# Two transformer layers with attention, routed experts, state space and quantised feed-forward

A Trainium2 kernel in raw Bass, and a series of changes to it. Each change is traced through the code, then its result is given.

The kernel keeps the activations in the SBUF tensor `X` and runs self attention, cross attention, routed experts, a state-space stage, a second cross attention and a feed-forward stage over it, then stores it. In `attention` every engine walks the same list `cfg.plan(i)` in each iteration, and each entry works on batch `b = i + off`. SP loads and stacks operands by DMA, PE fills a two-slot PSUM `ring`, the scores `sT` and the weighted sums `oT`, Activation takes exponentials and evacuates, DVE copies, reduces and normalises, and Pool splits operands and adds the bias. Explicit semaphores order all of this: `w_loaded` and `w_ready` gate the start, `in_ready` covers the inputs, and `filled` and `by` pass ring slots between PE and their readers.

## The inputs

The reference program's inputs, by name, type and shape:

~~~text
x: float32 [16, 256, 128]
ctx_768: float32 [16, 1601, 96]
L0_attn_qkv_w: float32 [384, 128]
L0_attn_out_w: float32 [128, 128]
L0_attn_out_b: float32 [128]
L0_xattn_w_q: float32 [128, 128]
L0_xattn_b_q: float32 [128]
L0_xattn_w_k: float32 [96, 128]
L0_xattn_b_k: float32 [128]
L0_xattn_w_v: float32 [96, 128]
L0_xattn_b_v: float32 [128]
L0_xattn_w_o: float32 [128, 128]
L0_xattn_b_o: float32 [128]
L0_ffn_gate_w: float32 [32, 128]
L0_ffn_e_bias: float32 [32]
L0_ffn_up_w: float32 [32, 64, 128]
L0_ffn_down_w: float32 [32, 128, 64]
L0_ffn_shared_up_w: float32 [256, 128]
L0_ffn_shared_down_w: float32 [128, 256]
L1_attn_A_log: float32 [128, 16]
L1_attn_B_mat: float32 [128, 16]
L1_attn_C_mat: float32 [128, 16]
L1_attn_D_vec: float32 [128]
L1_attn_W_dt: float32 [128, 128]
L1_attn_b_dt: float32 [128]
L1_xattn_Wq: float32 [128, 128]
L1_xattn_bq: float32 [128]
L1_xattn_Wkv: float32 [256, 96]
L1_xattn_bkv: float32 [256]
L1_xattn_Wo: float32 [128, 128]
L1_xattn_bo: float32 [128]
L1_ffn_W_fc: float32 [512, 128]
L1_ffn_b_fc: float32 [512]
L1_ffn_A_fc: float32 [16, 128]
L1_ffn_B_fc: float32 [512, 16]
L1_ffn_W_proj: float32 [128, 512]
L1_ffn_b_proj: float32 [128]
L1_ffn_A_proj: float32 [16, 512]
L1_ffn_B_proj: float32 [128, 16]
~~~

## The kernel

This version passes the check below. Parts that the changes do not touch are left out, as marked.

~~~python
from contextlib import ExitStack
import numpy as np
import concourse.bass as bass
from concourse import mybir
F32 = mybir.dt.float32
BF16 = mybir.dt.bfloat16
ALU = mybir.AluOpType
ACT = mybir.ActivationFunctionType
AX = mybir.AxisListType
P = 128
B, S, D = 16, 256, 128
H, DH = 16, 8
NKV, DC = 1601, 96
QT = S // P
NT = B * QT
EPS = 1e-5
SCALE = 1.0 / float(np.sqrt(np.float32(DH)))
PARTS = 3
PAIRS = H // 2
QUADS = 4
ROWS = P // 2
PASSES = (((0, 0), (0, 1), (1, 0), (1, 1), (0, 2)), ((2, 0), (1, 2), (2, 1), (2, 2)))
SHIFT = len(PASSES[1])
NPROD = PARTS * PARTS
VR = DH + 1
ONES_BF16 = 0x3F803F80
class Attention:
# ... lines 28 to 108 left out
    def ring(self, i):
        return [e for e in self.plan(i) if e[0] in self.reader]
    def count(self, units, who):
        return sum(who is None or self.reader[e[0]] == who for e in units)
    def base(self, i, who):
        return sum(self.count(self.ring(m), who) for m in range(self.first_it, i))
    def read(self, i, op, index, off):
        who = self.reader[op]
        for d in range(0, -4, -1):
            units = self.ring(i + d)
            at = [n for n, e in enumerate(units) if e == (op, index, off - d)]
            if at:
                return self.base(i + d, who) + self.count(units[:at[0] + 1], who)
        raise ValueError((op, index, off))
    def parity(self, i, k):
        return (self.base(i, None) + k) % 2
    def sT_bank(self, b, g):
        return g % 3 if self.cross else (b * self.nb + g) % 3
    def sT_before(self, b, g):
        n = b * self.nb + g
        for m in range(n - 1, -1, -1):
            if self.sT_bank(m // self.nb, m % self.nb) == self.sT_bank(b, g):
                return m + 1 - b * self.nb
        return None
def attention(nc, top, cfg, X, ident_f, ident_b, src_T, wts):
    n = cfg.name
    with ExitStack() as ctx:
        def sb(name, shape, dt):
            return ctx.enter_context(nc.sbuf_tensor(f"{n}_{name}", shape, dt))
        def pb(name, shape, dt):
            return ctx.enter_context(nc.psum_tensor(f"{n}_{name}", shape, dt))
        def sem(name):
            return top.enter_context(nc.semaphore(f"{n}_{name}"))
        NK, NB, UQ, CPS, NPR = cfg.keys, cfg.nb, cfg.uq, cfg.cps, cfg.npr
        NKP = NK + NK % 2
        NCHK = cfg.nch
        KD, KIN = (DC + 1, DC) if cfg.cross else (D, D)
        VB = cfg.qbufs
        wq = sb("wq", [D, D], F32)
        wk = sb("wk", [KD, D], F32)
        wv = sb("wv", [KD, D], F32)
        wo = sb("wo", [D, D], F32)
        bq = sb("bq", [D, 1], F32)
        bo = sb("bo", [P, D], F32)
        xT = sb("xT", [D, S], F32) if cfg.cross else None
        sT_in = [sb(f"in{j}", [KD, NK], F32) for j in range(2)]
        qf = sb("qf", [D, S], F32)
        kf = sb("kf", [D, NK], F32)
        res = sb("res", [D, 512], F32)
        if cfg.cross:
            qparts = sb("qparts", [D, PARTS, S], BF16)
            kparts = sb("kparts", [D, PARTS, NKP], BF16)
            Qs = [sb(f"Q{j}", [P, PAIRS, 2, S], BF16) for j in range(cfg.qbufs)]
            Ks = [sb(f"K{j}", [P, PAIRS, 2, NKP], BF16) for j in range(cfg.kbufs)]
        else:
# ... lines 164 to 167 left out
        V = sb("V", [P, VB, NCHK, H, VR], F32)
# ... lines 169 to 188 left out
        oT = pb("oT", [P, 512], F32)
        w_loaded = sem("w_loaded")
        w_ready = sem("w_ready")
        rows_set = sem("rows_set")
        in_ready = [sem(f"in_ready{j}") for j in range(2)]
        biased = sem("biased")
        filled = sem("filled")
        by = {"dve": sem("ring_dve"), "act": sem("ring_act")}
        split_q = sem("split_q")
        split_k = sem("split_k")
        stacked_q = sem("stacked_q")
        stacked_k = [sem(f"stacked_k{g}") for g in range(cfg.kgroups)]
        max_done = sem("max_done")
        max_split = sem("max_split")
        max_rows = [sem(f"max_rows{g}") for g in range(QUADS)]
        scored = sem("scored")
        exped = sem("exped")
        weighed = sem("weighed")
        o_out = sem("o_out")
        recips = sem("recips")
        ln_dve = sem("ln_dve")
        ln_pool = sem("ln_pool")
        NV = len(cfg.bursts)
        NW = QUADS * NV
        READY = 6 + 2 * (KD - KIN)
        SQ = 4
        SK = 4 * len(cfg.ksplit)
        STK = 16 * NPROD
        LOADED = 16 * (8 if cfg.cross else 6)
        KG = PAIRS // cfg.kgroups
        KP = P // cfg.kgroups
        def rows(c):
            return cfg.chunks[c][1]
        iterations = range(cfg.first_it, cfg.last_it + 1)
        def slot_free(pe, i, k):
            units = cfg.ring(i)[:k]
            for m in range(i - 1, cfg.first_it - 1, -1):
                if len(units) < 2:
                    units = cfg.ring(m) + units
            if len(units) >= 2:
                who = cfg.reader[units[-2][0]]
                pe.wait_ge(by[who], cfg.base(i, who) + cfg.count(cfg.ring(i)[:k], who) - cfg.count(units[-1:], who))
        def split(eng, src, dst, sm, at):
            r = res[:, 0:src.shape[1]]
            ones = one[:, :].broadcast_to([P, src.shape[1]])
            eng.tensor_tensor(dst[0], src, ones, ALU.mult).then_inc(sm, 1)
            eng.wait_ge(sm, at + 1)
            eng.tensor_tensor(r, src, dst[0], ALU.subtract).then_inc(sm, 1)
            eng.wait_ge(sm, at + 2)
            eng.tensor_tensor(dst[1], r, ones, ALU.mult).then_inc(sm, 1)
            eng.wait_ge(sm, at + 3)
            eng.tensor_tensor(dst[2], r, dst[1], ALU.subtract).then_inc(sm, 1)
        def split_step(eng, op, ix, off, i):
            b = i + off
            if op == "SPLIT_Q":
                eng.wait_ge(by["dve"], cfg.read(i, "Q", (0,), off))
                if b > 0:
                    if cfg.cross:
# ... lines 247 to 251 left out
            if op == "SPLIT_K":
                j = ix[0]
                eng.wait_ge(by["dve"], cfg.read(i, "K", (cfg.split_of[j],), off))
                if j == 0:
                    if b > 0:
                        for g in range(cfg.kgroups):
                            eng.wait_ge(stacked_k[g], STK * b)
                    eng.wait_ge(split_q, SQ * (b + 1))
                else:
                    eng.wait_ge(split_k, SK * b + 4 * j)
                s, w = cfg.ksplit[j]
                split(eng, kf[:, s:s + w], [kparts[:, a, s:s + w] for a in range(PARTS)],
                      split_k, SK * b + 4 * j)
        def splitter(b):
            return "dve" if b == 0 else "pool"
        block = ctx.enter_context(nc.Block())
        @block.sync
        def _(sp):
            for dst, w in ((wq, "wq"), (wk, "wk"), (wv, "wv"), (wo, "wo")):
                n_in = wts[w].shape[0] // 16 * 16
                sp.dma_start(dst[0:n_in, :], wts[w][0:n_in]).then_inc(w_loaded, 16)
                if n_in < wts[w].shape[0]:
                    sp.dma_start(dst[n_in:, :], wts[w][n_in:]).then_inc(w_loaded, 16)
            sp.dma_start(bq[:, :], wts["bq"].rearrange("(p o) -> p o", o=1)).then_inc(w_loaded, 16)
            sp.dma_start(bo[:, :], wts["bo"].partition_broadcast(P)).then_inc(w_loaded, 16)
            for i in iterations:
                for op, ix, off in cfg.plan(i):
                    b = i + off
                    if op in ("LOAD_X", "LOAD_C"):
                        if b >= 2:
                            sp.wait_ge(by["dve"], cfg.read(i, "V", (len(cfg.chunk_units) - 1,), off - 2))
                        sp.dma_start(sT_in[b % 2][0:KIN, :], src_T[b]).then_inc(in_ready[b % 2], 16)
                    elif op == "STACK_Q":
                        if b == 0:
                            sp.wait_ge(rows_set, cfg.qbufs)
                        if b >= cfg.qbufs:
                            sp.wait_ge(scored, NB * (b - cfg.qbufs + 1))
                        sp.wait_ge(split_q, SQ * (b + 1))
                        Q = Qs[b % cfg.qbufs]
                        for t, pairs in enumerate(PASSES):
                            for r, (a, _) in enumerate(pairs):
                                sp.dma_start(Q[r:P:DH, :, t, :], qparts[:, a, :]).then_inc(stacked_q, 16)
                    elif op == "STACK_K":
                        g = ix[0]
                        if b == 0:
                            sp.wait_ge(rows_set, cfg.qbufs + cfg.kbufs)
                        if b >= cfg.kbufs and not (cfg.cross and g == 0):
                            sp.wait_ge(scored, NB * (b - cfg.kbufs) + NB // cfg.kgroups * (g + 1))
                        if g == 0:
                            sp.wait_ge(split_k, SK * (b + 1))
                        for t, pairs in enumerate(PASSES):
                            for r, (qa, ka) in enumerate(pairs):
                                if cfg.cross:
                                    sp.dma_start(Ks[0][r:P:DH, g * KG:(g + 1) * KG, t, 0:NK],
                                                 kparts[g * KP:(g + 1) * KP, ka, 0:NK]).then_inc(stacked_k[g], 16)
                                else:
                                    sp.dma_start(stacks[b % cfg.kbufs][r:P:DH, t, :, :, :],
                                                 parts[:, qa:PARTS + ka + 1:PARTS + ka - qa, :])\
                                      .then_inc(stacked_k[0], 16)
                    elif op == "ROWS":
                        g = ix[0]
                        sp.wait_ge(by["act"], cfg.read(i, "MT", (g,), off))
                        sp.dma_start(Qs[b % cfg.qbufs][SHIFT:P:DH, 2 * g:2 * g + 2, 1, :], mst[:, g % 2, :])\
                          .then_inc(max_rows[g], 16)
        @block.gpsimd
        def _(pool):
            pool.memset(half_neg[:, :], -0.5).then_inc(w_ready, 1)
            pool.memset(eps[:, :], EPS).then_inc(w_ready, 1)
            pool.memset(one[:, :], 1.0).then_inc(w_ready, 1)
            pool.memset(mp[:, :, :, :, :, :].rearrange("p b t j d k -> p (b t j d k)"), 0.0).then_inc(w_ready, 1)
            pool.memset(V[:, :, :, :, DH:VR].rearrange("p b c h o -> p (b c h) o"), 1.0).then_inc(w_ready, 1)
            for T, v in [(T, 0) for T in Qs] + [(T, ONES_BF16) for T in Ks]:
                flat = T.rearrange("p a t n -> p (a t n)") if cfg.cross else T.rearrange("p a t n -> p (t a) n")
                pool.memset(flat.bitcast(mybir.dt.uint32), v).then_inc(rows_set, 1)
            pool.wait_ge(w_loaded, LOADED)
            pool.wait_ge(w_ready, READY)
            for i in iterations:
                for op, ix, off in cfg.plan(i):
# ... lines 330 to 332 left out
                    if op == "A" and ix[1] == cfg.max_units - 1:
# ... lines 334 to 343 left out
                        else:
                            pool.wait_ge(by["dve"], cfg.read(i, op, ix, off))
                        if b * QUADS + g >= 2:
                            pool.wait_ge(max_rows[(g + 2) % QUADS], 16 * (b + g // 2))
                        pool.tensor_tensor(dst[0], src, ones, ALU.mult).then_inc(max_split, 1)
                        pool.wait_ge(max_split, 4 * gq + 1)
                        pool.tensor_tensor(left, src, dst[0], ALU.subtract).then_inc(max_split, 1)
                        pool.wait_ge(max_split, 4 * gq + 2)
                        pool.tensor_tensor(dst[1], left, ones, ALU.mult).then_inc(max_split, 1)
                        pool.wait_ge(max_split, 4 * gq + 3)
                        pool.tensor_tensor(dst[2], left, dst[1], ALU.subtract).then_inc(max_split, 1)
                    if op == "BIAS":
                        if cfg.cross:
                            pool.wait_ge(by["act"], cfg.read(i, "XT", (0,), off))
                        xb = X[:, QT * b:QT * (b + 1), :]
                        pool.tensor_tensor(xb, xb, bo[:, :].unsqueeze(1).broadcast_to([P, QT, D]), ALU.add)\
# ... lines 360 to 366 left out
        def _(pe):
            pe.wait_ge(w_loaded, LOADED)
            pe.wait_ge(w_ready, READY)
            for i in iterations:
                k = 0
                for op, ix, off in cfg.plan(i):
                    b = i + off
                    if op in cfg.reader:
                        slot_free(pe, i, k)
                        R = ring[:, cfg.parity(i, k), :]
# ... lines 377 to 381 left out
                    elif op == "Q":
                        if cfg.cross:
                            pe.wait_ge(by["act"], cfg.read(i, "XT", (0,), off))
                        else:
                            pe.wait_ge(in_ready[b % 2], 16 * (b // 2 + 1))
                        pe.matmul(R[:, 0:S], wq[:, :], (xT if cfg.cross else sT_in[b % 2])[:, :],
                                  start=True, stop=True).then_inc(filled, 1)
                    elif op == "K":
                        lo, hi = cfg.key_units[ix[0]]
                        if lo == 0 and cfg.cross:
                            pe.wait_ge(in_ready[b % 2], 16 * (b // 2 + 1))
                        for s in range(lo, hi, 512):
                            w = min(512, hi - s)
# ... lines 395 to 404 left out
                    elif op == "A":
                        g, a = ix
                        Q, K = Qs[b % cfg.qbufs], Ks[b % cfg.kbufs]
# ... lines 408 to 436 left out
                    elif op == "B":
                        g, cp, pk = ix
                        Q, K = Qs[b % cfg.qbufs], Ks[b % cfg.kbufs]
                        u = g * UQ + 4 * cp + 2 * pk
                        pair = 2 * g + pk
                        if cp == 0 and pk == 0:
                            pe.wait_ge(max_rows[g], 16 * (b + 1))
                        before = [x for x in (cfg.sT_before(b, u), cfg.sT_before(b, u + 1)) if x is not None]
                        if before:
                            pe.wait_ge(exped, b * NB + max(before))
                        cs = range(2 * cp, min(2 * cp + 2, NCHK))
                        for c in cs:
                            s, r = cfg.chunks[c]
                            for t in range(2):
                                for j in range(2):
                                    mm = pe.matmul(sT[0:r, cfg.sT_bank(b, u + j), (c % 2) * S:(c % 2 + 1) * S],
                                                   K[ROWS * j:ROWS * (j + 1), pair, t, s:s + r],
                                                   Q[ROWS * j:ROWS * (j + 1), pair, t, :],
                                                   start=(t == 0), stop=(t == 1), skip_group_check=True)
                                    if t == 1 and c == cs[-1]:
                                        mm.then_inc(scored, 1)
                    elif op == "PV":
                        g, n_ = ix
                        gq = b * QUADS + g
                        pe.wait_ge(exped, b * NB + g * UQ + 4 * (cfg.bursts[n_][-1] // 2) + 4)
                        if n_ == 0:
                            if b * QUADS + g > 0:
                                pe.wait_ge(o_out, gq)
                            if g == 0:
                                pe.wait_ge(by["dve"], cfg.read(i, "V", (len(cfg.chunk_units) - 1,), off))
                        for c in cfg.bursts[n_]:
                            r = rows(c)
                            for j in range(4):
                                slot = (g * UQ + 4 * (c // 2) + j) % NPR
                                mm = pe.matmul(oT[32 * j:32 * j + VR, 0:S], V[0:r, b % VB, c, 4 * g + j, :],
                                               Pr[0:r, slot, (c % 2) * S:(c % 2 + 1) * S],
                                               start=(c == 0), stop=(c == NCHK - 1), tile_position=(0, 32 * j),
                                               skip_group_check=True)
                        mm.then_inc(weighed, 1)
                    elif op == "OX":
                        half = ix[0]
                        pe.wait_ge(o_out, b * QUADS + 2 * half + 2)
                        for t in range(QT):
                            for g in range(2):
                                mm = pe.transpose(R[:, (2 * t + g) * P:(2 * t + g + 1) * P],
                                                  OTs[:, 2 * half + g, t * P:(t + 1) * P], ident_f[:, :])
                        mm.then_inc(filled, 1)
                    elif op == "ONT":
                        pe.wait_ge(by["dve"], cfg.read(i, "OX", (1,), off))
                        for t in range(QT):
                            mm = pe.transpose(R[:, t * P:(t + 1) * P], On[:, t, :], ident_f[:, :])
                        mm.then_inc(filled, 1)
                    elif op == "OUT":
                        pe.wait_ge(by["act"], cfg.read(i, "ONT", (0,), off))
                        for t in range(QT):
                            mm = pe.matmul(R[:, t * D:(t + 1) * D], OnT[:, t * P:(t + 1) * P], wo[:, :],
# ... lines 493 to 495 left out
        def _(act):
            act.wait_ge(w_ready, READY)
            for i in iterations:
                k = 0
                for op, ix, off in cfg.plan(i):
                    b = i + off
                    if op in cfg.reader:
                        R = ring[:, cfg.parity(i, k), :]
                        if cfg.reader[op] == "act":
                            act.wait_ge(filled, cfg.base(i, None) + k + 1)
                        k += 1
                    if op == "XT":
                        act.activation(xT[:, :], R[:, 0:S], ACT.Copy).then_inc(by["act"], 1)
                    elif op == "MT":
                        g = ix[0]
                        if b * QUADS + g >= 2:
                            act.wait_ge(max_rows[(g + 2) % QUADS], 16 * (b + g // 2))
                        act.activation(mst[:, g % 2, :], R[0:4 * DH, 0:P].bitcast(BF16), ACT.Copy)\
                           .then_inc(by["act"], 1)
                    elif op == "B":
                        g, cp, pk = ix
                        for j in range(2):
                            u = g * UQ + 4 * cp + 2 * pk + j
                            act.wait_ge(scored, b * NB + u + 1)
                            if b * NB + u >= NPR:
                                was = (u - NPR) % NB
                                last = min(was % UQ // 4 * 2 + 1, NCHK - 1)
                                done = was // UQ * NV + 1 + [last in cs for cs in cfg.bursts].index(True)
                                act.wait_ge(weighed, b * NW + done - (NW if u < NPR else 0))
                            nc_ = min(2, NCHK - 2 * cp)
                            r = rows(2 * cp)
                            act.activation(Pr[0:r, u % NPR, 0:nc_ * S], sT[0:r, cfg.sT_bank(b, u), 0:nc_ * S],
                                           ACT.Exp).then_inc(exped, 1)
                    elif op == "EV":
                        g = ix[0]
                        gq = b * QUADS + g
                        act.wait_ge(weighed, (gq + 1) * NV)
                        if b > 0:
                            act.wait_ge(by["dve"], cfg.read(i, "OX", (g // 2,), off - 1))
                        act.activation(OTs[:, g, :], oT[:, 0:S], ACT.Copy).then_inc(o_out, 1)
                    elif op == "ONT":
                        act.activation(OnT[:, :], R[:, 0:S], ACT.Copy).then_inc(by["act"], 1)
        @block.vector
        def _(dve):
            dve.memset(oT[:, :], 0.0).then_inc(w_ready, 1)
            if cfg.cross:
                for T in sT_in:
                    dve.memset(T[KIN:KD, :], 1.0).then_inc(w_ready, 1)
            dve.wait_ge(w_ready, READY)
            for i in iterations:
                k = 0
                for op, ix, off in cfg.plan(i):
                    b = i + off
                    if op in cfg.reader:
                        R = ring[:, cfg.parity(i, k), :]
                        if cfg.reader[op] == "dve":
                            dve.wait_ge(filled, cfg.base(i, None) + k + 1)
                        k += 1
                    if op in ("SPLIT_Q", "SPLIT_K") and splitter(b) == "dve":
                        split_step(dve, op, ix, off, i)
                    if op == "K":
                        lo, hi = cfg.key_units[ix[0]]
                        if lo == 0 and b > 0:
                            dve.wait_ge(split_k, SK * b)
                        dve.tensor_copy(kf[:, lo:hi], R[:, 0:hi - lo]).then_inc(by["dve"], 1)
                    elif op == "Q":
                        if b > 0:
                            dve.wait_ge(split_q, SQ * b)
                        dve.tensor_scalar(qf[:, :], R[:, 0:S], bq[:, 0:1], SCALE, ALU.add, ALU.mult)\
                           .then_inc(by["dve"], 1)
                    elif op == "V":
                        lo, hi = cfg.chunk_units[ix[0]]
# ... lines 568 to 573 left out
                        if full < hi:
                            r = rows(full)
                            last = dve.tensor_copy(
                                V[0:r, b % VB, full, :, 0:DH],
                                R[0:r, (full - lo) * D:(full - lo + 1) * D].rearrange("p (h d) -> p h d", d=DH))
                        last.then_inc(by["dve"], 1)
                    elif op == "A":
                        g, a = ix
# ... lines 582 to 584 left out
                        if cfg.cross:
                            pk, t, blk = a // 8, a // 4 % 2, a % 4
                            dve.tensor_reduce(nm4[:, g % 2, t, :, pk, blk],
                                              R.rearrange("p (j n) -> p j n", j=2)[:, :, 0:cfg.block],
                                              AX.X, ALU.max, negate=True).then_inc(by["dve"], 1)
                            if a == cfg.max_units - 1:
                                dve.wait_ge(by["dve"], cfg.read(i, op, ix, off))
                                dve.tensor_reduce(nm[:, g % 2].rearrange("p t j k -> p (t j k)"),
                                                  nm4[:, g % 2].rearrange("p t j k c -> p (t j k) c"),
                                                  AX.X, ALU.min).then_inc(max_done, 1)
                        else:
                            dve.tensor_reduce(nm[:, g % 2, :, :, a].rearrange("p t j -> p j t"),
                                              R.rearrange("p (j t n) -> p j t n", j=2, t=QT),
                                              AX.X, ALU.max, negate=True).then_inc(by["dve"], 1)
                    elif op == "OX":
                        half = ix[0]
# ... lines 601 to 603 left out
                        dve.tensor_tensor(
                            On[:, :, half * D // 2:(half + 1) * D // 2].rearrange("p t (h d) -> p t h d", d=DH),
                            o[:, :, :, 0:DH], rden[:, half].unsqueeze(3).broadcast_to([P, QT, H // 2, DH]),
                            ALU.mult).then_inc(by["dve"], 1)
                    elif op == "OUT":
                        xb = X[:, QT * b:QT * (b + 1), :]
                        dve.wait_ge(biased, b + 1)
                        dve.tensor_tensor(y[:, :, :], R[:, 0:QT * D].rearrange("p (t f) -> p t f", t=QT),
                                          xb, ALU.add).then_inc(by["dve"], 1)
                        dve.wait_ge(by["dve"], cfg.read(i, op, ix, off))
                        for t in range(QT):
                            dve.bn_stats(stats[:, t, :], y[:, t, :]).then_inc(ln_dve, 1)
# ... lines 616 to 624 left out
def constants(nc, ctx, x_dram, X, ident_f, ident_b, ones_row):
    x_in = ctx.enter_context(nc.semaphore("x_in"))
    set_ = ctx.enter_context(nc.semaphore("constants_set"))
# ... lines 628 to 630 left out
        def _(sp):
            for q in range(4):
                n = NT // 4
                sp.dma_start(X[:, q * n:(q + 1) * n, :],
                             x_dram.rearrange("b (t p) f -> p (b t) f", p=P)[:, q * n:(q + 1) * n, :])\
                  .then_inc(x_in, 16)
            sp.wait_ge(x_in, 16 * 4)
            sp.nop()
        @block.gpsimd
        def _(pool):
            pool.memset(ident_f[:, :], 0.0).then_inc(set_, 1)
            pool.memset(ident_b[:, :], 0.0).then_inc(set_, 1)
            pool.memset(ones_row[:, :], 1.0).then_inc(set_, 1)
            pool.wait_ge(set_, 3)
            for m in (ident_f, ident_b):
                pool.affine_select(out=m[:, :], in_=m[:, :], compare_op=ALU.not_equal, fill=1.0, base=0,
                                   pattern=[[-1, P]], channel_multiplier=1).then_inc(set_, 1)
def store(nc, ctx, X, out):
    stored = ctx.enter_context(nc.semaphore("stored"))
    with nc.Block() as block:
        @block.sync
        def _(sp):
            sp.dma_start(out.rearrange("b (t p) f -> p (b t) f", p=P), X[:, :, :]).then_inc(stored, 16)
            sp.wait_ge(stored, 16)
T = B * S
BLK = 512
BT = BLK // P
NBLK = T // BLK
NE, NGRP, TOPK, TOPG = 32, 8, 6, 4
MI, SI = 64, 256
ROUTED_SCALE = 2.5
SCALING = 2.0
def tiles(x, i):
    return x[:, i * BT:(i + 1) * BT, :] if isinstance(i, int) else x[:, bass.ds(i * BT, BT), :]
def experts(nc, top, X, ident_f, ident_b, a):
    NC = NE * MI // P
    NCH = NC + SI // P
    with ExitStack() as ctx:
        def sb(name, shape, dt):
            return ctx.enter_context(nc.sbuf_tensor(f"moe_{name}", shape, dt))
        def sem(name):
            return top.enter_context(nc.semaphore(f"moe_{name}"))
# ... lines 673 to 704 left out
        bank = ctx.enter_context(nc.psum_tensor("moe_bank", [P, 8, 512], F32))
        ROUTE = 44
        NW = 2 * NCH // 4
# ... lines 708 to 746 left out
        def _(sp):
            sp.dma_start(raw_gate[:, :], a["L0_ffn_gate_w"]).then_inc(loaded, 16)
            sp.dma_start(ebias[:, :], a["L0_ffn_e_bias"].partition_broadcast(P)).then_inc(loaded, 16)
            sp.dma_start(raw_up[:, 0:NC, :], a["L0_ffn_up_w"].rearrange("(m e) i h -> (e i) m h", e=P // MI))\
              .then_inc(loaded, 16)
            sp.dma_start(raw_up[:, NC:NCH, :], a["L0_ffn_shared_up_w"].rearrange("(m p) h -> p m h", p=P))\
              .then_inc(loaded, 16)
            sp.dma_start(raw_down[:, 0:NC, :].rearrange("h m (e i) -> h (m e) i", e=P // MI),
                         a["L0_ffn_down_w"].rearrange("e h i -> h e i")).then_inc(loaded, 16)
            sp.dma_start(raw_down[:, NC:NCH, :].rearrange("h m i -> h (m i)"), a["L0_ffn_shared_down_w"])\
              .then_inc(loaded, 16)
# ... lines 758 to 1014 left out
def state_space(nc, top, X, ident_f, A_log, B_mat, C_mat, D_vec, W_dt, b_dt):
    with ExitStack() as ctx:
        def sb(name, shape, dt):
            return ctx.enter_context(nc.sbuf_tensor(f"ssm_{name}", shape, dt))
        def sem(name):
            return top.enter_context(nc.semaphore(f"ssm_{name}"))
        N = A_log.shape[1]
        HALF = T // 2
        HT = HALF // P
        QTR = T // 4
# ... lines 1025 to 1045 left out
        bank = ctx.enter_context(nc.psum_tensor("ssm_bank", [P, 8, 512], F32))
# ... lines 1047 to 1067 left out
        def _(sp):
            for dst, src in ((raw_w[:, :], W_dt), (a_log[:, :], A_log), (bmat[:, :], B_mat),
                             (cmat[:, 0:N], C_mat), (cmat[:, N:N + 1], D_vec.rearrange("(p o) -> p o", o=1)),
                             (bias[:, :], b_dt.rearrange("(p o) -> p o", o=1))):
                sp.dma_start(dst, src, allow_slow_non_contiguous=True).then_inc(loaded, 16)
        @block.gpsimd
        def _(pool):
            pool.memset(eps[:, :], EPS).then_inc(consts, 1)
            pool.memset(half_neg[:, :], -0.5).then_inc(consts, 1)
            pool.wait_ge(consts, 2)
            with pool.Fori(0, NBLK) as i:
                pool.wait_ge(ln_dve, i * (1 + 3 * BT) + 1 + 2 * BT)
                pool.tensor_tensor(rstd[:, :], mv[:, :, 1], eps[:, :], ALU.add).then_inc(ln_pool, 1)
                pool.wait_ge(ln_pool, 2 * i + 1)
                pool.tensor_tensor(rstd[:, :], rstd[:, :], half_neg[:, :], ALU.pow).then_inc(ln_pool, 1)
        @block.tensor
        def _(pe):
# ... lines 1085 to 1090 left out
            pe.transpose(bank[:, 0, 0:D], raw_w[:, :], ident_f[:, :]).then_inc(turned, 1)
            pe.wait_ge(w_ready, 1)
            for b in range(NBLK):
                pe.wait_ge(u_ready, b + 1)
# ... lines 1095 to 1113 left out
        def _(act):
            act.wait_ge(turned, NBLK + 1)
            act.activation(w[:, :], bank[:, 0, 0:D], ACT.Copy).then_inc(w_ready, 1)
            act.wait_ge(loaded, 16 * 6)
            act.activation(neg_a[:, 0:N], a_log[:, :], ACT.Exp).then_inc(w_ready, 1)
            for c in range(4):
                zs = dt[:, c * QTR:(c + 1) * QTR]
                act.wait_ge(z_ready, c + 1)
                if c >= 2:
                    act.wait_ge(softs, 5 * (c - 1))
                act.activation(scratch(c, 0), zs, ACT.Abs).then_inc(acts, 1)
                act.wait_ge(acts, 4 * c + 1)
                act.activation(scratch(c, 0), scratch(c, 0), ACT.Exp, scale=-1.0).then_inc(acts, 1)
                act.wait_ge(softs, 5 * c + 1)
                act.activation(scratch(c, 2), scratch(c, 1), ACT.Ln).then_inc(acts, 1)
                act.wait_ge(acts, 4 * c + 3)
                act.activation(scratch(c, 3), scratch(c, 2), ACT.Exp, scale=-1.0).then_inc(acts, 1)
            with act.Fori(0, N // 2) as i:
                for k in range(2):
                    n = 2 * i + k
                    act.wait_ge(rated, n + 1)
                    for h in range(2):
                        act.wait_ge(scanned, 2 * n + h + 1)
                        act.activation(decay[:, h, :].rearrange("p (b s) -> p b s", s=S)[:, :, 1:S],
                                       dt[:, h * HALF:(h + 1) * HALF].rearrange("p (b s) -> p b s", s=S)[:, :, 1:S],
                                       ACT.Exp, scale=rate[:, k:k + 1]).then_inc(decayed, 1)
        @block.vector
        def _(dve):
# ... lines 1142 to 1153 left out
            dve.tensor_tensor(diag[:, :, :], ident_f[:, :].unsqueeze(1).broadcast_to([D, N + 1, D]),
                              cmat[:, :].unsqueeze(2).broadcast_to([D, N + 1, D]), ALU.mult).then_inc(diags, 1)
            dve.wait_ge(w_ready, 2)
            dve.tensor_scalar(neg_a[:, 0:N], neg_a[:, 0:N], -1.0, None, ALU.mult).then_inc(diags, 1)
            dve.memset(neg_a[:, N:N + 2], 0.0).then_inc(diags, 1)
# ... lines 1159 to 1200 left out
def feed_forward(nc, top, X, ident_f, ones_row, W_fc, b_fc, A_fc, B_fc, W_proj, b_proj, A_proj, B_proj):
    with ExitStack() as ctx:
        def sb(name, shape, dt):
            return ctx.enter_context(nc.sbuf_tensor(f"ffn_{name}", shape, dt))
        def sem(name):
            return top.enter_context(nc.semaphore(f"ffn_{name}"))
        F = W_fc.shape[0]
        FC = F // P
        R = A_fc.shape[0]
        QMAX = 127.0
        ROUND = 1.5 * 2.0 ** 23
# ... lines 1212 to 1235 left out
        bank = ctx.enter_context(nc.psum_tensor("ffn_bank", [P, 8, 512], F32))
# ... lines 1237 to 1248 left out
        LOADS = 8
        QSTEPS = 9
        @block.sync
        def _(sp):
            for dst, src in ((raw[:, 0, :, :], W_fc.rearrange("(c p) i -> p c i", p=P)),
                             (raw[:, 1, :, :].rearrange("p c j -> p (c j)"), W_proj),
                             (a_fc[:, :], A_fc), (b_fc_raw[:, :, :], B_fc.rearrange("(c p) r -> p c r", p=P)),
                             (a_proj[:, :], A_proj), (b_proj_raw[:, :], B_proj),
                             (bias1[:, :], b_fc.rearrange("(c p) -> p c", p=P)),
                             (bias2[:, :], b_proj.rearrange("(o n) -> o n", o=1))):
                sp.dma_start(dst, src, allow_slow_non_contiguous=True).then_inc(loaded, 16)
        @block.gpsimd
        def _(pool):
            pool.memset(eps[:, :], EPS).then_inc(consts, 1)
            pool.memset(half_neg[:, :], -0.5).then_inc(consts, 1)
            pool.wait_ge(q_steps, 1)
            pool.partition_all_reduce(peaks[:, :], peak[:, :], P, bass.bass_isa.ReduceOp.max).then_inc(peaked, 1)
            pool.wait_ge(consts, 2)
            with pool.Fori(0, NBLK) as i:
                pool.wait_ge(ln_dve, i * (1 + 3 * BT) + 1 + 2 * BT)
                pool.tensor_tensor(rstd[:, :], mv[:, :, 1], eps[:, :], ALU.add).then_inc(ln_pool, 1)
                pool.wait_ge(ln_pool, 2 * i + 1)
                pool.tensor_tensor(rstd[:, :], rstd[:, :], half_neg[:, :], ALU.pow).then_inc(ln_pool, 1)
# ... lines 1272 to 1318 left out
        def _(act):
            for b in range(NBLK):
                act.wait_ge(turned, b + 1)
                act.activation(xT[:, b * BLK:(b + 1) * BLK], bank[:, b, :], ACT.Copy).then_inc(took, 1)
            act.wait_ge(turned, NBLK + 1)
            act.activation(bT[:, 0:F], bank[0:R, 0, :], ACT.Copy, scale=SCALING).then_inc(took, 1)
            act.activation(bT[:, F:F + D], bank[0:R, 1, 0:D], ACT.Copy, scale=SCALING).then_inc(took, 1)
            act.wait_ge(turned, NBLK + 2)
            act.activation(w1[:, :], bank[:, 2, :], ACT.Copy).then_inc(took, 1)
            act.wait_ge(turned, NBLK + 3)
            act.activation(w2[:, :, :].rearrange("p c n -> p (c n)"), bank[:, 3, :], ACT.Copy).then_inc(took, 1)
            act.wait_ge(loaded, 16 * LOADS)
            with act.Fori(0, NBLK) as i:
                for m in range(FC):
                    act.wait_ge(hidden, i * FC + m + 1)
                    act.activation(g[:, m, :], bank[:, m, :], ACT.Gelu, bias=bias1[:, m:m + 1]).then_inc(gelus, 1)
        @block.vector
        def _(dve):
            steps = [0]
            def link(ins):
                steps[0] += 1
                ins.then_inc(q_steps, 1)
                dve.wait_ge(q_steps, steps[0])
            dve.wait_ge(loaded, 16 * LOADS)
            flat = lambda x: x[:, :, :, :].rearrange("p w c j -> p w (c j)")
            both = lambda x: x[:, :].unsqueeze(2).broadcast_to([P, 2, F])
            link(dve.tensor_reduce(peak[:, :], flat(raw), AX.X, ALU.max, apply_absolute_value=True))
            dve.wait_ge(peaked, 1)
            link(dve.tensor_scalar(scale[:, :], peaks[:, :], 1.0 / QMAX, None, ALU.mult))
            link(dve.reciprocal(peak[:, :], scale[:, :]))
            link(dve.tensor_tensor(flat(quant), flat(raw), both(peak), ALU.mult))
            link(dve.tensor_scalar(quant[:, :, :, :], quant[:, :, :, :], ROUND, -ROUND, ALU.add, ALU.add))
            link(dve.tensor_scalar(quant[:, :, :, :], quant[:, :, :, :], QMAX, -QMAX - 1.0, ALU.min, ALU.max))
            link(dve.tensor_tensor(flat(quant), flat(quant), both(scale), ALU.mult))
            link(dve.tensor_tensor(flat(tmp), flat(quant), flat(raw), ALU.subtract))
            link(dve.tensor_tensor(flat(quant), flat(tmp), flat(raw), ALU.add))
            assert steps[0] == QSTEPS
            per = 1 + 3 * BT
            with dve.Fori(0, NBLK) as i:
                dve.wait_ge(summed, i + 1)
                dve.tensor_tensor(y[:, :, :], bank[:, 4, :].rearrange("p (t f) -> p t f", t=BT), tiles(X, i),
                                  ALU.add).then_inc(ln_dve, 1)
                layernorm(dve, y, X, i, stats, mv, rstd, ln_dve, i * per + 1, ln_pool, 2 * i + 2, seen)
                dve.wait_ge(ln_dve, i * per + per)
def build(nc, a, out):
    with ExitStack() as ctx:
        def sb(name, shape, dt):
            return ctx.enter_context(nc.sbuf_tensor(name, shape, dt))
        X = sb("X", [P, NT, D], F32)
# ... lines 1368 to 1372 left out
        attention(nc, ctx, Attention("self", S), X, ident_f, ident_b, a["x_T"], weights("self"))
        attention(nc, ctx, Attention("cross0", NKV), X, ident_f, ident_b, a["ctx_T"], weights("cross0"))
        experts(nc, ctx, X, ident_f, ident_b, a)
        state_space(nc, ctx, X, ident_f, *(a["L1_attn_" + k] for k in
                                           ("A_log", "B_mat", "C_mat", "D_vec", "W_dt", "b_dt")))
        attention(nc, ctx, Attention("cross1", NKV), X, ident_f, ident_b, a["ctx_T"], weights("cross1"))
        feed_forward(nc, ctx, X, ident_f, ones_row, *(a["L1_ffn_" + k] for k in
                     ("W_fc", "b_fc", "A_fc", "B_fc", "W_proj", "b_proj", "A_proj", "B_proj")))
        store(nc, ctx, X, out)
_INS = ["x", "L0_ffn_gate_w", "L0_ffn_e_bias", "L0_ffn_up_w", "L0_ffn_down_w", "L0_ffn_shared_up_w",
        "L0_ffn_shared_down_w", "L1_attn_A_log", "L1_attn_B_mat", "L1_attn_C_mat", "L1_attn_D_vec",
        "L1_attn_W_dt", "L1_attn_b_dt", "L1_ffn_W_fc", "L1_ffn_b_fc", "L1_ffn_A_fc", "L1_ffn_B_fc",
        "L1_ffn_W_proj", "L1_ffn_b_proj", "L1_ffn_A_proj", "L1_ffn_B_proj"]
def by_pairs(w, groups):
    return w.reshape(w.shape[:-1] + (groups, PAIRS // groups, 2 * DH)).swapaxes(-1, -2).reshape(w.shape)
def layouts(inputs):
    x, c = inputs["x"], inputs["ctx_768"]
    out = {"x_T": x.transpose(0, 2, 1),
           "ctx_T": c.transpose(0, 2, 1)}
    def put(n, q, k, v, o, bq, bo, groups):
        out.update({n + "_wq": by_pairs(q, 1), n + "_wk": by_pairs(k, groups), n + "_wv": v, n + "_wo": o,
                    n + "_bq": by_pairs(bq, 1), n + "_bo": bo})
    qkv = inputs["L0_attn_qkv_w"].T
    put("self", qkv[:, 0:D], qkv[:, D:2 * D], qkv[:, 2 * D:], inputs["L0_attn_out_w"].T, np.zeros(D, np.float32),
        inputs["L0_attn_out_b"], 1)
    w = {k: inputs["L0_xattn_" + k] for k in ("w_q", "b_q", "w_k", "b_k", "w_v", "b_v", "w_o", "b_o")}
    under = lambda m, r: np.concatenate([m, r[None]], axis=0)
    put("cross0", w["w_q"], under(w["w_k"], w["b_k"]), under(w["w_v"], w["b_v"]), w["w_o"], w["b_q"], w["b_o"], QUADS)
    w = {k: inputs["L1_xattn_" + k] for k in ("Wq", "bq", "Wkv", "bkv", "Wo", "bo")}
    kv = under(w["Wkv"].T, w["bkv"]).reshape(DC + 1, H, 2, DH)
    put("cross1", w["Wq"].T, kv[:, :, 0].reshape(DC + 1, D), kv[:, :, 1].reshape(DC + 1, D), w["Wo"].T,
        w["bq"], w["bo"], QUADS)
    return out
def kernel(**inputs):
    import numpy as _np
    import concourse.bacc as _bacc
    from concourse import mybir as _mybir
# ... lines 1410 to 1415 left out
    for name, v in given.items():
        a = _np.ascontiguousarray(v)
        arrays[f"in_{name}_dram"] = a
        args[name] = nc.dram_tensor(f"in_{name}_dram", a.shape, _mybir.dt.from_np(a.dtype),
                                    kind="ExternalInput").ap()
    out = nc.dram_tensor("out_dram", arrays["in_x_dram"].shape, _mybir.dt.float32, kind="ExternalOutput").ap()
# ... lines 1422 to 1425 left out
~~~

## The check

Each version is built for the chip and then run in the instruction-level simulator with its race detector on. The run must end, and the outputs must be finite and agree with the reference within bounds. A version can fail by a data race (a PSUM bank conflict among them), a semaphore race, a deadlock, NaN or inf, wrong values, a read of memory that it has not written, or a refusal by the build. The simulator fills memory that was never written with NaN and refuses most reads of bytes that still belong to an earlier tile.

## Change 1, to the kernel above

~~~diff
--- before.py
+++ after.py
@@ -462,8 +462,9 @@
                         if n_ == 0:
                             if b * QUADS + g > 0:
                                 pe.wait_ge(o_out, gq)
-                            if g == 0:
-                                pe.wait_ge(by["dve"], cfg.read(i, "V", (len(cfg.chunk_units) - 1,), off))
+                        for unit, (lo, _) in enumerate(cfg.chunk_units):
+                            if g == 0 and lo in cfg.bursts[n_]:
+                                pe.wait_ge(by["dve"], cfg.read(i, "V", (unit,), off))
                         for c in cfg.bursts[n_]:
                             r = rows(c)
                             for j in range(4):
~~~

The change replaces the single wait for the last V unit, made before the first PV burst of group 0, with a wait per V unit, made at the burst that contains the unit's first chunk. Two things are to be checked: whether every chunk in `cfg.bursts[n_]` lies in a unit whose `by["dve"]` count has been awaited by then, and whether groups after 0 read `V` only after all its units are awaited.

`cfg.read(i, "V", (unit,), off)` is the `by["dve"]` count that includes DVE's copy of that unit, and DVE is a strict FIFO. The matmuls carry `start=(c == 0)` and `stop=(c == NCHK - 1)`, and the `exped` wait takes `cfg.bursts[n_][-1]` as the highest chunk of a burst, so bursts climb from chunk 0. A unit's first chunk `lo` therefore sits in the same burst as any chunk of that unit or in an earlier one. The wait stands before the burst's matmuls, PE passes it in program order, and the count never falls, so every chunk read in group 0 follows its copy. The last unit's count is asked for no earlier than before, so no new circle of waits arises.

For g above 0, burst 0 waits for `o_out` >= `gq`, which is b * QUADS + g. The `EV` of group g - 1 gives that count only after `weighed` >= (b * QUADS + g) * NV, which takes in all NV bursts of group 0. Those bursts awaited every unit, so later groups read a complete `V`.

Verdict: it passes the check.

Result: the version passed the check.

## Change 2, to the kernel above

~~~diff
--- before.py
+++ after.py
@@ -210,7 +210,7 @@
         ln_pool = sem("ln_pool")
         NV = len(cfg.bursts)
         NW = QUADS * NV
-        READY = 6 + 2 * (KD - KIN)
+        READY = 6
         SQ = 4
         SK = 4 * len(cfg.ksplit)
         STK = 16 * NPROD
~~~

The change sets `READY` to 6 for both attention kinds and leaves the memsets that increment `w_ready` as they are. Two things are to be checked: whether `w_ready` reaching `READY` in cross attention implies that every memset counted on it has finished, and whether the matmuls that read row `KIN` of `sT_in` are ordered after the memsets of that row.

Pool adds one to `w_ready` for each of `half_neg`, `eps`, `one`, `mp` and `V`, which is five. DVE adds one for `oT` and, in cross attention, one for the last row of each of two `sT_in` buffers, which is three. The total is eight and the wait asks for six. The two queues run unordered against each other, so six may be five Pool memsets with `oT`, or all three DVE memsets with the first three of Pool. Self attention has exactly six increments, so its wait is exact. In cross0, Activation's block opens with `act.wait_ge(w_ready, READY)`, while PE and Pool wait for `w_loaded` first. That wait can pass after different sets of memsets.

Row `KIN`, which is 96, gets its ones from `dve.memset(T[KIN:KD, :], 1.0)`. The load writes `sT_in[b % 2][0:KIN, :]`, so `in_ready` speaks for rows 0 to 95 only. With five Pool memsets and `oT` counted, `pe.wait_ge(w_ready, READY)` passes while both row memsets are pending. Neither wait orders the read; `w_ready` is a semaphore race.

Verdict: it fails with a semaphore race.

Result: the version failed with a semaphore race.

~~~text
SemaphoreRace: Activation (I-25104) waits for semaphore $129 cross0_w_ready >= 6, which can be met by Pool (I-7607) (incremented it to 1), Pool (I-7608) (incremented it to 2), DVE (I-30908) (incremented it to 3), Pool (I-7609) (incremented it to 4), DVE (I-30909) (incremented it to 5), Pool (I-7610) (incremented it to 6) and also by Pool (I-7607) (incremented it to 1), Pool (I-7608) (incremented it to 2), DVE (I-30908) (incremented it to 3), Pool (I-7609) (incremented it to 4), Pool (I-7610) (incremented it to 6), Pool (I-7611) (incremented it to 8): on hardware the wait may pass after either.
~~~

## Change 3, to the kernel above

~~~diff
--- before.py
+++ after.py
@@ -214,7 +214,7 @@
         SQ = 4
         SK = 4 * len(cfg.ksplit)
         STK = 16 * NPROD
-        LOADED = 16 * (8 if cfg.cross else 6)
+        LOADED = 16 * 6
         KG = PAIRS // cfg.kgroups
         KP = P // cfg.kgroups
         def rows(c):
~~~

The change sets `LOADED` to 16 * 6 for both attention kinds and leaves the weight loads as they are. Two things are to be checked: whether `w_loaded` reaching `LOADED` in cross attention implies that every DMA counted on it has landed, and whether each reader of `wo`, `bq` and `bo` is ordered after the load of that buffer.

In cross attention `wk` and `wv` have DC + 1 = 97 rows, and `n_in` is 97 // 16 * 16 = 96, so each takes two DMAs. With one each for `wq`, `wo`, `bq` and `bo` there are eight, and `w_loaded` receives 8 * 16 = 128. `LOADED` is 96. All eight are issued back to back on SP without a wait between them, and the Trainium skill's DMA page states that completion is not FIFO per issuing engine. Any six may supply 96, for instance the first six or the last six. In self attention every weight has 128 rows, six DMAs give exactly 96, and the wait is exact. In cross0, `pe.wait_ge(w_loaded, LOADED)` can pass after different sets of loads, which is a semaphore race.

PE reads `wo` in `OUT` behind that same wait. DVE reads `bq` in `Q` after `filled`, which PE raises behind it too. Pool reads `bo` in `BIAS` behind its own wait for 96. With two loads free to be missing, none of the three buffers is guaranteed by its wait.

Verdict: it fails with a semaphore race.

Result: the version failed with a semaphore race.

~~~text
SemaphoreRace: PE (I-9040) waits for semaphore $128 cross0_w_loaded >= 96, which can be met by SP (I-6623) (incremented it to 16), SP (I-6624) (incremented it to 32), SP (I-6625) (incremented it to 48), SP (I-6626) (incremented it to 64), SP (I-6627) (incremented it to 80), SP (I-6628) (incremented it to 96) and also by SP (I-6625) (incremented it to 48), SP (I-6626) (incremented it to 64), SP (I-6627) (incremented it to 80), SP (I-6628) (incremented it to 96), SP (I-6629) (incremented it to 112), SP (I-6630) (incremented it to 128): on hardware the wait may pass after either.
~~~
